# A change to a kernel

A Trainium2 kernel in raw Bass. Each change is traced through the code before it is run; then its result is given, and at the end why.

## The inputs

From the reference program:

~~~python
kernel_name = 'mk_macaron_d1_jaxref_r8_80d7d2'
~~~

The reference program's inputs, by name, type and shape:

~~~text
L0_attn_x: float32 [8, 1024, 128]
L0_attn_Wq: float32 [128, 128]
L0_attn_bq: float32 [128]
L0_attn_Wk: float32 [128, 128]
L0_attn_bk: float32 [128]
L0_attn_Wv: float32 [128, 128]
L0_attn_bv: float32 [128]
L0_attn_Wp: float32 [128, 128]
L0_attn_bp: float32 [128]
L0_ffn_gate_w: float32 [128, 16]
L0_ffn_gate_b: float32 [16]
L0_ffn_w1: float32 [16, 128, 176]
L0_ffn_b1: float32 [16, 176]
L0_ffn_w3: float32 [16, 128, 176]
L0_ffn_b3: float32 [16, 176]
L0_ffn_w2: float32 [16, 176, 128]
L0_ffn_b2: float32 [16, 128]
L0_ffn_sw1: float32 [128, 352]
L0_ffn_sb1: float32 [352]
L0_ffn_sw3: float32 [128, 352]
L0_ffn_sb3: float32 [352]
L0_ffn_sw2: float32 [352, 128]
L0_ffn_sb2: float32 [128]
~~~

## The kernel

This version passes the check below. Parts that the changes do not touch are left out, as marked.

~~~python
from contextlib import ExitStack, contextmanager
import concourse.bass as bass
from concourse import mybir
F32 = mybir.dt.float32
# ... lines 5 to 10 stand in the diff
ds = bass.ds
P = 128
D = 128
HEAD_DIM = 8
E = 16
INTER = 176
UP = 2 * INTER
SH = 352
GROUPS = 8
GT = 8
TILES = GROUPS * GT
TOKENS = TILES * P
K_TOP = 2
SLOT_TILES = TOKENS * K_TOP // P + E
PAIRS = SLOT_TILES // 2
ROW = D + 2
CHUNK = 4
CHUNKS = TILES // CHUNK
FEAT = [(0, 128), (128, 128), (256, 96)]
# ... lines 30 to 36 stand in the diff
def phase(nc):
    sems = []
    def sem(name):
        sems.append(nc.alloc_semaphore(name=name))
        return sems[-1]
# ... lines 42 to 44 left out
def wait(eng, sem, value):
    if not (isinstance(value, int) and value <= 0):
        eng.wait_ge(sem, value)
def build(nc, x, wq, bq, wk, bk, wv, bv, wp, bp, gate_w, gate_b, w1, b1, w3, b3, w2, b2,
          sw1, sb1, sw3, sb3, sw2, sb2, out, xs_dram, ys_dram, resid, x3):
    top = ExitStack()
    with top:
        def sb(name, shape, dt=F32, ctx=top):
            return ctx.enter_context(nc.sbuf_tensor(name, shape, dt))
        def ps(name, shape, ctx, dt=F32):
            return ctx.enter_context(nc.psum_tensor(name, shape, dt))
        def sem(name):
            return top.enter_context(nc.semaphore(name))
        class W:
            pass
        k = W()
        k.w13h, k.w13l = sb("w13h", [P, E * UP], F32R), sb("w13l", [P, E * UP], F32R)
        k.w2hl = sb("w2hl", [A0 + 1, 2, E, 2 * D], F32R)
        k.b13 = sb("b13", [33, E * UP], F32R)
        k.sw13h, k.sw13l = sb("sw13h", [P, 2 * SH], F32R), sb("sw13l", [P, 2 * SH], F32R)
        k.sw2hl = sb("sw2hl", [P, 3, 2 * D], F32R)
        k.sb13 = sb("sb13", [P, 2, 3])
# ... lines 67 to 76 stand in the diff
        k.iota_j = sb("iota_j", [1, SLOT_TILES])
        k.carry = sb("carry", [P, E * TILES])
        k.nhalf = sb("nhalf", [P, GT])
# ... lines 80 to 88 stand in the diff
        x3_v = x3.rearrange("b (p i) d -> p b i d", i=GT)
        ys_v = ys_dram.rearrange("(r c) d -> r (c d)", c=K_TOP)[0:TOKENS, :]
        ys_v = ys_v.rearrange("(b p i) d -> p b i d", i=GT, p=P)
# ... lines 92 to 100 stand in the diff
        combine(nc, k, sb, resid_v, ys_v, out_v)
def fill(eng, k, xs, n):
    rows = xs.rearrange("(a j p) c -> a p j c", j=PADS, p=P)
# ... lines 104 to 168 stand in the diff
                pool.memset(k.carry[:], 1.0).then_inc(base, 1)
                pool.wait_ge(base, 1)
                pool.affine_select(out=k.ident[:], in_=k.ident[:], compare_op=ALU.not_equal,
                                   fill=1.0, base=0, pattern=[[-1, P]], channel_multiplier=1)
                pool.affine_select(out=k.tri[:], in_=k.tri[:], compare_op=ALU.is_ge, fill=0.0,
                                   base=-1, pattern=[[1, P]], channel_multiplier=-1)
# ... lines 175 to 179 left out
                pool.affine_select(out=heads, in_=heads, compare_op=ALU.is_ge, fill=0.0,
                                   base=HEAD_DIM - 1,
                                   pattern=[[HEAD_DIM, D // HEAD_DIM], [0, HEAD_DIM]],
                                   channel_multiplier=-1)
                pool.memset(k.carry[:].rearrange("p (e t) -> p e t", e=E)[:, :, 0:1], 0.0)
                pool.iota(k.iota_e[:], pattern=[[1, E]], base=0, channel_multiplier=0,
                          allow_small_or_imprecise_dtypes=True)
# ... lines 187 to 209 stand in the diff
                    act.dma_start(dst, src).then_inc(small, 16)
# ... lines 211 to 290 stand in the diff
                    if s < 7:
# ... lines 292 to 315 stand in the diff
                        wait(pe, xt_ready, g)
                        for t in range(GT):
# ... lines 318 to 342 stand in the diff
        xs_in = [t(f"xs{r}", [P, CHUNK, D]) for r in range(2)]
        rx = [t(f"rx{r}", [P, CHUNK, D]) for r in range(2)]
# ... lines 345 to 352 stand in the diff
        act_f = [t(f"actf{r}", [P, 512]) for r in range(2)]
        ah, al = (t(s, [P, 3, 512], F32R) for s in ("ah", "al"))
        p_route = ps(f"r{n}_proute", [P, 2, 512], ctx)
# ... lines 356 to 365 stand in the diff
        in_ready = [sem(f"s{n}_in{r}") for r in range(2)]
        rx_ready = [sem(f"s{n}_rx{r}") for r in range(2)]
        stored = [sem(f"s{n}_st{r}") for r in range(2)]
        def steps(eng, step, first=-1, after=1):
            for c in range(first, 2):
                step(c, c)
            with eng.Fori(0, 6) as i:
                step(2, 2 * i + 2)
                step(3, 2 * i + 3)
            for c in range(14, CHUNKS + after):
                step(c, c)
        def turn(c, cv, r):
            return 16 * (c // 2 + 1) if isinstance(cv, int) else 8 * (cv - r) + 16
        def chunk_of(ap, c, cv):
            b = cv // 2 if isinstance(cv, int) else None
            h = c % 2
            if b is None:
                b = (cv - h) // 2
            return ap[:, ds(b, 1), h * CHUNK:(h + 1) * CHUNK].rearrange("p b i d -> p (b i) d")
# ... lines 385 to 402 stand in the diff
            @block.gpsimd
            def _(pool):
                rows = xrow[:, :, D:D + 1].bitcast(I32).rearrange("p (b i) a -> p b (i a)", i=GT)
# ... lines 406 to 411 stand in the diff
                    pool.indirect_dma_start(xs, bass.IndirectOffsetOnAxis(slot[0][:, q:q + 1], 0),
                                            xrow[:, q, :], None).then_inc(sent0, 16)
                pool.wait_ge(sent0, 16 * TILES)
# ... lines 415 to 420 stand in the diff
                for q in range(TILES):
                    pool.indirect_dma_start(xs, bass.IndirectOffsetOnAxis(slot[1][:, q:q + 1], 0),
                                            xrow[:, q, :], None).then_inc(sent1, 16)
                pool.wait_ge(sent1, 16 * TILES)
            @block.vector
            def _(dve):
                links = [0]
                def link(ins):
# ... lines 429 to 468 stand in the diff
                                            tot[:].rearrange("p e t -> p (e t)"), 0.0,
                                            ALU.mult, ALU.add))
                link(dve.tensor_scalar(need[:], incl[:, :, TILES - 1], 63.5, 1.0 / P, ALU.add,
# ... lines 472 to 476 left out
                link(dve.tensor_tensor(incl[:], incl[:], tot[:], ALU.subtract))
                link(dve.scalar_tensor_tensor(
# ... lines 479 to 492 stand in the diff
                                                  texp[:], ALU.is_ge, ALU.add))
                dve.tensor_scalar(k.tile_expert[:], texp[:], float(E - 1), None, ALU.min)
                dve.memset(ah[96:97, 2].bitcast(F32), 1.0)
                dve.memset(al[96:97, 2].bitcast(F32), 0.0)
                def step(c, cv):
                    for f in range(3):
                        m, mv = 3 * c + f, 3 * cv + f
# ... lines 500 to 517 left out
                        if f == 1 and c >= 1:
# ... lines 519 to 526 left out
                            dve.scalar_tensor_tensor(rx[r][:], z[:, :, 0:D], 0.5, rx[r][:],
                                                     ALU.mult, ALU.add).then_inc(outh, 1)
                            dve.wait_ge(outh, cv)
                            dve.scalar_tensor_tensor(ro[r][:], z[:, :, D:2 * D], 0.5, rx[r][:],
                                                     ALU.mult, ALU.add).then_inc(outr, 1)
# ... lines 532 to 541 stand in the diff
                               ).then_inc(tot_done, 1)
                def step(c, cv):
                    for f in range(3):
                        m, mv = 3 * c + f, 3 * cv + f
                        if 0 <= c < CHUNKS:
                            w = FEAT[f][1]
                            act.wait_ge(up, mv + 1)
                            wait(act, aa, mv - 1)
                            act.activation(sil[m % 2][0:w], p_hg[m % 2][0:w, 0], ACT.Silu,
                                           bias=k.sb13[0:w, 0, f:f + 1]).then_inc(silu, 1)
                        if 1 <= m <= 3 * CHUNKS:
                            g, w = (f - 1) % 3, FEAT[(f - 1) % 3][1]
                            act.wait_ge(aa, mv)
                            wait(act, down, mv - 3)
                            act.activation(ah[0:w, g], act_f[(m - 1) % 2][0:w], ACT.Copy
                                           ).then_inc(ahi, 1)
                        if f == 1 and c < CHUNKS - 1:
                            r = (c + 1) % 2
                            act.wait_ge(xpose, cv + 2)
                            wait(act, up, 3 * cv)
                            act.activation(xth[r][:], p_x[:], ACT.Copy).then_inc(hi, 1)
                steps(act, step)
            @block.tensor
            def _(pe):
                def step(c, cv):
                    for f in range(3):
# ... lines 568 to 590 left out
                        if 2 <= m <= 3 * CHUNKS + 1:
# ... lines 592 to 596 left out
                            for q in range(CHUNK):
# ... lines 598 to 601 left out
                                          skip_group_check=True)
                                last = pe.matmul(z[:, o:o + D], al[0:w, g, tok],
# ... lines 604 to 620 stand in the diff
        xin = [sb(f"e{n}_x{r}", [P, 2, ROW], ctx=ctx) for r in range(RING)]
        y = [sb(f"e{n}_y{r}", [P, 2, D], ctx=ctx) for r in range(RING)]
# ... lines 623 to 634 left out
        (xpose, xhi, xlo, up, silu, aa, apose, ahi, alo, down, yhi, yy, passed) = (
            sem(f"e{n}_{s}") for s in names)
        x_in = [sem(f"e{n}_in{r}") for r in range(RING)]
        sent = [sem(f"e{n}_sent{r}") for r in range(RING)]
        rows = xs.rearrange("(j t p) c -> p j t c", t=2, p=P)
        LOOPED = (PAIRS - RING) // RING
        def steps(eng, step, last):
            for j in range(-1, 3):
                step(j, j)
            with eng.Fori(0, LOOPED) as i:
                for u in range(RING):
                    step(3 + u, RING * i + (3 + u))
            for j in range(3 + RING * LOOPED, last):
                step(j, j)
        with nc.Block() as block:
            @block.sync
            def _(sp):
                for r in range(RING):
                    sp.dma_start(xin[r][:], rows[:, r]).then_inc(x_in[r], 16)
                with sp.Fori(1, PAIRS // RING) as i:
                    for r in range(RING):
                        sp.wait_ge(sent[r], 32 * i)
                        sp.dma_start(xin[r][:],
# ... lines 658 to 664 stand in the diff
                with pool.Fori(0, PAIRS // RING) as i:
                    for r in range(RING):
                        pool.wait_ge(yy, RING * i + (r + 1))
                        pool.sem_inc(passed, 1)
# ... lines 669 to 676 left out
            def _(dve):
# ... lines 678 to 680 left out
                def step(j, jv):
# ... lines 682 to 697 left out
                    if 2 <= j:
                        s = (j - 2) % RING
                        dve.wait_ge(yhi, jv - 1)
                        for t in range(2):
                            last = dve.scalar_tensor_tensor(
# ... lines 703 to 810 left out
        rs, x2, x3s = t2("rs", [P, GT, D]), t2("x2", [P, GT, D]), t2("x3", [P, GT, D])
        yt = t2("yt", [P, GT, 2 * D])
        xh, xt = sb("t_xh", [P, GT, D], ctx=ctx), t2("xt", [P, GT * P])
        st, mv = sb("t_st", [P, GT, 6], ctx=ctx), sb("t_mv", [P, GT, 2], ctx=ctx)
        ve, rstd = sb("t_ve", [P, GT], ctx=ctx), sb("t_rstd", [P, GT], ctx=ctx)
# ... lines 816 to 822 left out
        in_ready = [sem(f"t_in{r}") for r in range(2)]
# ... lines 824 to 828 left out
        def steps(eng, step):
            for g in (-1, 0, 1):
                step(g, g)
            with eng.Fori(0, 2) as i:
                step(2, 2 * i + 2)
                step(3, 2 * i + 3)
            step(6, 6)
            step(7, 7)
        def turn(g, gv, r):
            return 16 * (g // 2 + 1) if isinstance(gv, int) else 8 * (gv - r) + 16
# ... lines 839 to 843 left out
                def step(g, gv):
                    r = (g + 1) % 2
                    if g < 7:
                        wait(sp, s["x2r"], gv)
                        sp.dma_start(rs[r][:], group(resid, gv + 1)).then_inc(in_ready[r], 16)
                        sp.dma_start(yt[r][:], group(ys, gv + 1)).then_inc(in_ready[r], 16)
                    if g >= 1:
                        sp.wait_ge(s["x3r"], gv)
                        sp.dma_start(group(x3, gv - 1), x3s[(g - 1) % 2][:]
                                     ).then_inc(stored[(g - 1) % 2], 16)
# ... lines 854 to 860 left out
                def step(g, gv):
                    if g < 7:
                        r = (g + 1) % 2
                        pool.wait_ge(in_ready[r], 2 * (turn(g + 1, gv if isinstance(gv, int)
                                                            else gv + 1, r)))
                        wait(pool, s["x3r"], gv)
                        pool.tensor_tensor(x2[r][:], yt[r][:, :, 0:D], yt[r][:, :, D:2 * D],
                                           ALU.add).then_inc(s["ysum"], 1)
                        pool.wait_ge(s["var"], gv + 2)
                        pool.tensor_tensor(rstd[:], ve[:], k.nhalf[:], ALU.pow
                                           ).then_inc(s["rstds"], 1)
# ... lines 872 to 885 left out
                        dve.sem_inc(s["passed"], 1)
# ... lines 887 to 1009 left out
        rs = [sb(f"c_rs{r}", [P, GT, D], ctx=ctx) for r in range(GROUPS)]
        yt = [sb(f"c_yt{r}", [P, GT, 2 * D], ctx=ctx) for r in range(4)]
        in_ready = [sem(f"c_in{r}") for r in range(GROUPS)]
# ... lines 1013 to 1039 left out
def kernel(**inputs):
# ... lines 1041 to 1045 left out
    for name in INS:
        a = np.ascontiguousarray(inputs["L0_" + name])
        arrays["in_" + name] = a
        args.append(nc.dram_tensor("in_" + name, a.shape, mybir.dt.from_np(a.dtype),
                                   kind="ExternalInput").ap())
    shape = [GROUPS, GT * P, D]
    args.append(nc.dram_tensor("out", shape, F32, kind="ExternalOutput").ap())
    xs = [nc.dram_tensor(f"xs{n}", [SLOT_TILES * P, ROW], F32).ap() for n in range(2)]
    ys = nc.dram_tensor("ys", [TOKENS * K_TOP + PADS * P, D], F32).ap()
    resid = nc.dram_tensor("resid", shape, F32).ap()
# ... lines 1056 to 1059 left out
~~~

## The check

Each version is built for the chip and then run in the instruction-level simulator with its race detector on. The run must end, and the outputs must be finite and agree with the reference within bounds. A version can fail by a data race, a semaphore race, a deadlock, NaN or inf, wrong values, a read of memory that it has not written, or a refusal by the build. The simulator fills memory that was never written with NaN and refuses most reads of bytes that still belong to an earlier tile. The race detector takes semaphore waits and drains, with what follows from them, as order. Queue order serves between TensorE's matmuls and transposes, except in the row-tile case below; on another engine it does not order a compute instruction's write after an earlier compute instruction's read, whatever the distance. It also counts as data races, when nothing orders them, two engines on one PSUM bank and 32-partition quadrant, reads included; two matmuls from different row tiles of one tiling mode into one bank and quadrant; and two Pool instructions in which different Q7 cores both read or both write the same 16 partitions, the cores being counted from each operand's start partition. A wait on an engine's compute instruction covers its earlier compute instructions. Most reads of SBUF or PSUM bytes last written under another tensor's name are refused, padding included.

## Change 1, to the kernel above

~~~diff
--- before.py
+++ after.py
@@ -5,6 +5,7 @@
 F32R = mybir.dt.float32r
 BF16 = mybir.dt.bfloat16
 I32 = mybir.dt.int32
+U32 = mybir.dt.uint32
 ACT = mybir.ActivationFunctionType
 ALU = mybir.AluOpType
 AX = mybir.AxisListType.X
@@ -30,7 +31,7 @@
 A0 = 96
 A1 = INTER - A0
 EPS = 1e-5
-RING = 6
+RING = 8
 PADS = 2 * RING
 MAGIC = float(3 << 22)
 @contextmanager
@@ -67,10 +68,9 @@
         k.wq, k.wkv, k.wp = sb("wq_s", [P, D]), sb("wkv_s", [P, 2 * D]), sb("wp_s", [P, D])
         k.bkvp = sb("bkvp", [33, 3 * D], F32R)
         k.bq = sb("bq_s", [P, 1])
-        k.gw, k.gb = sb("gw_s", [P, E]), sb("gb_s", [1, E])
+        k.gw, k.gb = sb("gw_s", [P, E]), sb("gb_s", [P, E])
         k.ident = sb("ident", [P, P])
         k.onesr = sb("onesr", [33, P], F32R)
-        k.ones1 = sb("ones1", [1, P])
         k.tri, k.onesb = sb("tri", [P, P], BF16), sb("onesb", [P, P], BF16)
         k.blockdiag = sb("blockdiag", [P, P])
         k.iota_e, k.ones_e = sb("iota_e", [P, E]), sb("ones_e", [P, E])
@@ -80,9 +80,9 @@
         k.tile_expert = sb("tile_expert", [1, SLOT_TILES], I32)
         k.pads = sb("pads", [P, PADS, ROW])
         k.s_fill = [sem("fill0"), sem("fill1")]
-        k.xs2 = xs_dram[1]
+        k.xs = xs_dram
         setup(nc, k, sb, ps, xs_dram, wq, bq, wk, bk, wv, bv, wp, bp, gate_w, gate_b,
-              w1, b1, w3, b3, w2, b2, sw1, sb1, sw3, sb3, sw2, sb2)
+              sw1, sb1, sw3, sb3, sw2, sb2)
         x_v = x.rearrange("b (p i) d -> p b i d", i=GT)
         out_v = out.rearrange("b (p i) d -> p b i d", i=GT)
         resid_v = resid.rearrange("b (p i) d -> p b i d", i=GT)
@@ -92,9 +92,14 @@
         for n, src in enumerate((x_v, x3_v)):
             with ExitStack() as ctx:
                 xrow = sb(f"xrow{n}", [P, TILES, ROW], ctx=ctx)
-                logits = sb(f"logits{n}", [P, TILES * E], ctx=ctx)
-                norm_and_gate(nc, k, sb, ps, n, src, xrow, logits)
-                route_and_share(nc, k, sb, ps, n, src, xrow, logits, xs_dram[n], resid_v)
+                r_ = W()
+                r_.onehot = [sb(f"onehot{n}{q}", [P, TILES, E], BF16, ctx) for q in range(K_TOP)]
+                r_.mask = sb(f"mask{n}", [P, TILES, E], BF16, ctx)
+                r_.ssum, r_.second = (sb(f"{m}{n}", [P, TILES], ctx=ctx)
+                                      for m in ("ssum", "second"))
+                norm_and_gate(nc, k, sb, ps, n, src, xrow, r_,
+                              (w1, b1, w3, b3, w2, b2) if n == 0 else None)
+                route_and_share(nc, k, sb, ps, n, src, xrow, r_, xs_dram[n], resid_v)
             experts(nc, k, sb, ps, n, xs_dram[n], ys_dram)
             if n == 0:
                 attention(nc, k, sb, ps, resid_v, ys_v, x3_v)
@@ -104,65 +109,45 @@
     for a in range(SLOT_TILES // PADS):
         eng.dma_start(rows[a], k.pads[:]).then_inc(k.s_fill[n], 16)
 def setup(nc, k, sb, ps, xs_dram, wq, bq, wk, bk, wv, bv, wp, bp, gate_w, gate_b,
-          w1, b1, w3, b3, w2, b2, sw1, sb1, sw3, sb3, sw2, sb2):
+          sw1, sb1, sw3, sb3, sw2, sb2):
     with phase(nc) as sem, ExitStack() as ctx:
-        raw13 = sb("raw13", [P, E, UP], ctx=ctx)
-        raw2 = sb("raw2", [A0 + 1, 2, E, D], ctx=ctx)
-        rawb = sb("rawb", [33, E, UP], ctx=ctx)
         raws13 = sb("raws13", [P, 2 * SH], ctx=ctx)
         raws2 = sb("raws2", [P, 3, D], ctx=ctx)
         rawa = sb("rawa", [33, 3 * D], ctx=ctx)
         zeroed, loaded, small = sem("su_zeroed"), sem("su_loaded"), sem("su_small")
-        hi, lo, built, base = sem("su_hi"), sem("su_lo"), sem("su_built"), sem("su_base")
-        pads_ready = sem("su_pads")
+        hi, built, base = sem("su_hi"), sem("su_built"), sem("su_base")
         halves = [
-            (raw13[:].rearrange("p e n -> p (e n)"), k.w13h[:], k.w13l[:]),
-            (raw2[:, 0], k.w2hl[:, 0, :, 0:D], k.w2hl[:, 0, :, D:2 * D]),
-            (raw2[0:A0, 1], k.w2hl[0:A0, 1, :, 0:D], k.w2hl[0:A0, 1, :, D:2 * D]),
             (raws13[:], k.sw13h[:], k.sw13l[:]),
             (raws2[:, 0:2], k.sw2hl[:, 0:2, 0:D], k.sw2hl[:, 0:2, D:2 * D]),
             (raws2[0:97, 2], k.sw2hl[0:97, 2, 0:D], k.sw2hl[0:97, 2, D:2 * D]),
         ]
-        bias_hi = [(rawb[:].rearrange("p e n -> p (e n)"), k.b13), (rawa[:], k.bkvp)]
         loads = [
-            (raw13[:, :, 0:INTER], w1.rearrange("e d n -> d e n")),
-            (raw13[:, :, INTER:UP], w3.rearrange("e d n -> d e n")),
-            (raw2[0:A0, 0], w2[:, 0:A0, :].rearrange("e k d -> k e d")),
-            (raw2[2 * A0 - INTER:A0, 1], w2[:, A0:INTER, :].rearrange("e k d -> k e d")),
-            (raw2[A0:A0 + 1, 0], b2.rearrange("(a e) d -> a e d", a=1)),
             (raws13[:, 0:SH], sw1), (raws13[:, SH:2 * SH], sw3),
             (raws2[:, 0:2], sw2[0:256, :].rearrange("(c p) d -> p c d", p=P)),
             (raws2[0:96, 2], sw2[256:SH, :]),
             (raws2[96:97, 2], sb2.rearrange("(a n) -> a n", a=1)),
         ]
         for r in (0, 32):
-            loads += [(rawb[r:r + 1, :, 0:INTER], b1.rearrange("(a e) n -> a e n", a=1)),
-                      (rawb[r:r + 1, :, INTER:UP], b3.rearrange("(a e) n -> a e n", a=1))]
             loads += [(rawa[r:r + 1, m * D:(m + 1) * D], b.rearrange("(a n) -> a n", a=1))
                       for m, b in enumerate((bk, bv, bp))]
-        smalls = [(k.wq[:], wq), (k.wkv[:, 0:D], wk), (k.wkv[:, D:2 * D], wv), (k.wp[:], wp),
-                  (k.bq[:], bq.rearrange("(p a) -> p a", a=1)), (k.gw[:], gate_w),
-                  (k.gb[:], gate_b.rearrange("(a n) -> a n", a=1))]
+        smalls = [(k.gw[:], gate_w), (k.gb[:], gate_b.partition_broadcast(P)),
+                  (k.wq[:], wq), (k.wkv[:, 0:D], wk), (k.wkv[:, D:2 * D], wv), (k.wp[:], wp),
+                  (k.bq[:], bq.rearrange("(p a) -> p a", a=1))]
         for m, b in enumerate((sb1, sb3)):
             smalls += [(k.sb13[0:w, m, f:f + 1], b[o:o + w].rearrange("(p a) -> p a", a=1))
                        for f, (o, w) in enumerate(FEAT)]
         with nc.Block() as block:
             @block.sync
             def _(sp):
-                sp.wait_ge(zeroed, 3)
+                sp.wait_ge(zeroed, 1)
                 for dst, src in loads:
                     sp.dma_start(dst, src).then_inc(loaded, 16)
-                sp.wait_ge(pads_ready, 1)
-                fill(sp, k, xs_dram[0], 0)
-                sp.wait_ge(k.s_fill[0], 16 * SLOT_TILES // PADS)
-                sp.wait_ge(small, 16 * len(smalls))
             @block.gpsimd
             def _(pool):
                 pool.memset(k.ident[:], 0.0)
                 pool.memset(k.tri[:], 1.0)
                 pool.memset(k.blockdiag[:], 1.0)
                 pool.memset(k.onesb[:], 1.0)
-                pool.memset(k.ones1[:], 1.0)
                 pool.memset(k.ones_e[:], 1.0)
                 pool.memset(k.nhalf[:], -0.5)
                 pool.memset(k.pads[:], 0.0)
@@ -187,23 +172,17 @@
                 pool.iota(k.iota_j[:], pattern=[[1, SLOT_TILES]], base=0, channel_multiplier=0,
                           allow_small_or_imprecise_dtypes=True)
                 pool.iota(k.pads[:, :, D:D + 1].bitcast(I32).rearrange("p j a -> p (j a)"),
-                          pattern=[[P, PADS]], base=TOKENS * K_TOP,
-                          channel_multiplier=1).then_inc(pads_ready, 1)
+                          pattern=[[P, PADS]], base=TOKENS * K_TOP, channel_multiplier=1)
             @block.vector
             def _(dve):
+                dve.memset(rawa[:], 0.0).then_inc(zeroed, 1)
                 dve.memset(k.onesr[:].bitcast(F32), 1.0)
-                dve.memset(rawb[:], 0.0).then_inc(zeroed, 1)
-                dve.memset(rawa[:], 0.0).then_inc(zeroed, 1)
-                dve.memset(raw2[0:32, 1], 0.0).then_inc(zeroed, 1)
                 for m, (raw, h, l) in enumerate(halves):
                     dve.wait_ge(hi, m + 1)
                     dve.tensor_tensor(l, raw, h.bitcast(F32), ALU.subtract)
-                for m, (raw, b) in enumerate(bias_hi):
-                    dve.wait_ge(hi, len(halves) + m + 1)
-                    dve.tensor_tensor(raw[32:33], raw[32:33], b[32:33].bitcast(F32),
-                                      ALU.subtract).then_inc(lo, 1)
-                    dve.wait_ge(lo, m + 1)
-                    dve.tensor_copy(b[32:33], raw[32:33])
+                dve.wait_ge(hi, len(halves) + 1)
+                dve.tensor_tensor(k.bkvp[32:33], rawa[32:33], k.bkvp[32:33].bitcast(F32),
+                                  ALU.subtract)
             @block.scalar
             def _(act):
                 for dst, src in smalls:
@@ -211,80 +190,172 @@
                 act.wait_ge(loaded, 16 * len(loads))
                 for raw, h, _l in halves:
                     act.activation(h, raw, ACT.Copy).then_inc(hi, 1)
-                for raw, b in bias_hi:
-                    act.activation(b[:], raw, ACT.Copy).then_inc(hi, 1)
-def norm_and_gate(nc, k, sb, ps, n, src, xrow, logits):
+                act.activation(k.bkvp[:], rawa[:], ACT.Copy).then_inc(hi, 1)
+                act.wait_ge(small, 16 * len(smalls))
+def norm_and_gate(nc, k, sb, ps, n, src, xrow, r_, weights):
     with phase(nc) as sem, ExitStack() as ctx:
         xg = [sb(f"a{n}_xg{r}", [P, GT, D], ctx=ctx) for r in range(2)]
         xh = [sb(f"a{n}_xh{r}", [P, GT, D], ctx=ctx) for r in range(2)]
         xt = [sb(f"a{n}_xt{r}", [P, GT * P], ctx=ctx) for r in range(2)]
         st = sb(f"a{n}_st", [P, GT, 6], ctx=ctx)
-        mv = [sb(f"a{n}_mv{r}", [P, GT, 2], ctx=ctx) for r in range(2)]
-        ve = [sb(f"a{n}_ve{r}", [P, GT], ctx=ctx) for r in range(2)]
+        mv, ve = sb(f"a{n}_mv", [P, GT, 2], ctx=ctx), sb(f"a{n}_ve", [P, GT], ctx=ctx)
         rs = [sb(f"a{n}_rs{r}", [P, GT], ctx=ctx) for r in range(2)]
+        nm = [sb(f"a{n}_nm{r}", [P, GT], ctx=ctx) for r in range(2)]
+        lgt, dev, ex = (sb(f"a{n}_{m}", [P, GT, E], ctx=ctx) for m in ("lgt", "dev", "ex"))
+        m8, i8 = sb(f"a{n}_m8", [P, GT, 8], ctx=ctx), sb(f"a{n}_i8", [P, GT, 8], U32, ctx)
+        idx = sb(f"a{n}_idx", [P, GT, 2], ctx=ctx)
         pt = [ps(f"a{n}_pt{r}", [P, GT * P], ctx) for r in range(2)]
         pl = [ps(f"a{n}_pl{r}", [P, 512], ctx) for r in range(2)]
+        if weights:
+            w1, b1, w3, b3, w2, b2 = weights
+            raw13 = [sb(f"raw13{r}", [P, 2, UP], ctx=ctx) for r in range(2)]
+            raw2 = [sb(f"raw2{r}", [A0 + 1, 2, 2, D], ctx=ctx) for r in range(2)]
+            rawb = [sb(f"rawb{r}", [33, 2, UP], ctx=ctx) for r in range(2)]
         in_ready = [sem(f"a{n}_in{r}") for r in range(2)]
-        stats, aggr, var, rstd = (sem(f"a{n}_{s}") for s in ("stats", "aggr", "var", "rstd"))
-        passed = sem(f"a{n}_passed")
-        xh_ready, kept, xpose = (sem(f"a{n}_{s}") for s in ("xh", "kept", "xpose"))
-        xt_ready, gate, lg = (sem(f"a{n}_{s}") for s in ("xt", "gate", "lg"))
+        kept = [sem(f"a{n}_kept{r}") for r in range(2)]
+        w_in = [sem(f"a{n}_win{r}") for r in range(2)]
+        names = ("stats", "aggr", "var", "rstd", "nmr", "passed", "xh", "xpose", "xt", "gate",
+                 "lgr", "maxed", "found", "idxr", "onehots", "devr", "exr", "summed", "whi",
+                 "wlo", "blo", "zeroed")
+        (stats, aggr, var, rstd, nmr, passed, xh_ready, xpose, xt_ready, gate, lg_ready, maxed,
+         found, idx_ready, onehots, dev_ready, ex_ready, summed, whi, wlo, blo, zeroed) = (
+            sem(f"a{n}_{s}") for s in names)
         def steps(eng, step):
-            step(-1, -1)
-            step(0, 0)
-            step(1, 1)
+            for g in (-1, 0, 1):
+                step(g, g)
             with eng.Fori(0, 2) as i:
                 step(2, 2 * i + 2)
                 step(3, 2 * i + 3)
-            step(6, 6)
-            step(7, 7)
+            for g in (6, 7, 8):
+                step(g, g)
+        def turn(s, g, r):
+            return 16 * (s // 2 + 1) if isinstance(g, int) else 8 * (g - r) + 16
+        def wslices(r, g):
+            es = ds(2 * g, 2)
+            w13h, w13l = (w[:, ds(2 * g * UP, 2 * UP)] for w in (k.w13h, k.w13l))
+            out = [(raw13[r][:].rearrange("p e n -> p (e n)"), w13h, w13l)]
+            for c, rows in ((0, A0 + 1), (1, A0)):
+                out.append((raw2[r][0:rows, c], k.w2hl[0:rows, c, es, 0:D],
+                            k.w2hl[0:rows, c, es, D:2 * D]))
+            return out
         with nc.Block() as block:
             @block.sync
             def _(sp):
-                def load(r, g):
-                    wait(sp, xh_ready, g - 1)
-                    sp.dma_start(xg[r][:], src[:, ds(g, 1)].rearrange("p b i d -> p (b i) d")
-                                 ).then_inc(in_ready[r], 16)
-                load(0, 0)
-                load(1, 1)
-                with sp.Fori(1, 4) as i:
-                    load(0, 2 * i)
-                    load(1, 2 * i + 1)
+                def load(s, g):
+                    sp.dma_start(xg[s % 2][:], src[:, ds(g, 1)].rearrange("p b i d -> p (b i) d")
+                                 ).then_inc(in_ready[s % 2], 16)
+                def load_weights(s, g):
+                    r, es = s % 2, ds(2 * g, 2)
+                    wait(sp, wlo, g - 1)
+                    wait(sp, blo, g - 1)
+                    parts = [
+                        (raw13[r][:, :, 0:INTER], w1[es].rearrange("e d n -> d e n")),
+                        (raw13[r][:, :, INTER:UP], w3[es].rearrange("e d n -> d e n")),
+                        (raw2[r][0:A0, 0], w2[es, 0:A0, :].rearrange("e k d -> k e d")),
+                        (raw2[r][2 * A0 - INTER:A0, 1],
+                         w2[es, A0:INTER, :].rearrange("e k d -> k e d")),
+                        (raw2[r][A0:A0 + 1, 0], b2[es].rearrange("(a e) d -> a e d", a=1))]
+                    for row in (0, 32):
+                        parts += [
+                            (rawb[r][row:row + 1, :, 0:INTER],
+                             b1[es].rearrange("(a e) n -> a e n", a=1)),
+                            (rawb[r][row:row + 1, :, INTER:UP],
+                             b3[es].rearrange("(a e) n -> a e n", a=1))]
+                    for dst, part in parts:
+                        sp.dma_start(dst, part).then_inc(w_in[r], 16)
+                def step(s, g):
+                    if s < 0:
+                        load(0, 0)
+                        load(1, 1)
+                        if weights:
+                            sp.wait_ge(zeroed, 1)
+                            load_weights(0, 0)
+                            load_weights(1, 1)
+                    elif s < 8:
+                        sp.wait_ge(xh_ready, g + 1)
+                        sp.dma_start(xrow[:, ds(g * GT, GT), 0:D], xh[s % 2][:]
+                                     ).then_inc(kept[s % 2], 16)
+                        if s < 6:
+                            load(s, g + 2)
+                            if weights:
+                                load_weights(s, g + 2)
+                steps(sp, step)
+                for r in range(2):
+                    sp.wait_ge(kept[r], 16 * GROUPS // 2)
             @block.vector
             def _(dve):
+                if weights:
+                    for r in range(2):
+                        dve.memset(rawb[r][:], 0.0)
+                        last = dve.memset(raw2[r][0:32, 1], 0.0)
+                    last.then_inc(zeroed, 1)
                 def step(s, g):
                     if s < 7:
                         r = (s + 1) % 2
-                        dve.wait_ge(in_ready[r], 16 * ((s + 1) // 2 + 1) if isinstance(g, int)
-                                    else 8 * (g + 1 - r) + 16)
+                        dve.wait_ge(in_ready[r], turn(s + 1, g if isinstance(g, int) else g + 1,
+                                                      r))
                         for t in range(GT):
                             last = dve.bn_stats(st[:, t], xg[r][:, t])
                         last.then_inc(stats, 1)
                         dve.wait_ge(stats, g + 2)
-                        wait(dve, xh_ready, g)
                         dve.sem_inc(passed, 1)
                         for t in range(GT):
-                            last = dve.bn_aggr(mv[r][:, t], st[:, t])
+                            last = dve.bn_aggr(mv[:, t], st[:, t])
                         last.then_inc(aggr, 1)
                         dve.wait_ge(aggr, g + 2)
-                        dve.tensor_scalar(ve[r][:], mv[r][:, :, 1], EPS, None, ALU.add
+                        dve.tensor_scalar(ve[:], mv[:, :, 1], EPS, None, ALU.add
                                           ).then_inc(var, 1)
-                    if s >= 0:
-                        r = s % 2
-                        dve.wait_ge(rstd, g + 1)
-                        wait(dve, xpose, g - 1)
-                        wait(dve, kept, g - 1)
+                    if s >= 1:
+                        h = ds((g - 1) * GT, GT)
+                        dve.wait_ge(gate, g)
+                        dve.tensor_tensor(
+                            lgt[:], pl[(s - 1) % 2][:, 0:GT * E].rearrange("p (t e) -> p t e",
+                                                                           e=E),
+                            k.gb[:].unsqueeze(1).to_broadcast([P, GT, E]), ALU.add
+                            ).then_inc(lg_ready, 1)
+                        dve.wait_ge(lg_ready, g)
+                        dve.sem_inc(passed, 1)
                         for t in range(GT):
-                            last = dve.tensor_scalar(xh[r][:, t], xg[r][:, t], mv[r][:, t, 0:1],
-                                                     rs[r][:, t:t + 1], ALU.subtract, ALU.mult)
-                        last.then_inc(xh_ready, 1)
+                            last = dve.max(m8[:, t], lgt[:, t])
+                        last.then_inc(maxed, 1)
+                        dve.wait_ge(maxed, g)
+                        dve.sem_inc(passed, 1)
+                        for t in range(GT):
+                            last = dve.max_index(i8[:, t], m8[:, t], lgt[:, t])
+                        last.then_inc(found, 1)
+                        wait(dve, ex_ready, g - 1)
+                        dve.tensor_tensor(dev[:], lgt[:],
+                                          m8[:, :, 0:1].to_broadcast([P, GT, E]), ALU.subtract
+                                          ).then_inc(dev_ready, 1)
+                        dve.tensor_tensor(r_.second[:, h], m8[:, :, 1], m8[:, :, 0],
+                                          ALU.subtract)
+                        dve.wait_ge(found, g)
+                        dve.tensor_copy(idx[:], i8[:, :, 0:2]).then_inc(idx_ready, 1)
+                    if s < 7:
+                        dve.wait_ge(rstd, g + 2)
+                        dve.scalar_tensor_tensor(nm[(s + 1) % 2][:], mv[:, :, 0], -1.0,
+                                                 rs[(s + 1) % 2][:], ALU.mult, ALU.mult
+                                                 ).then_inc(nmr, 1)
                     if s >= 1:
-                        dve.wait_ge(gate, g)
-                        dve.tensor_copy(logits[:, ds((g - 1) * (GT * E), GT * E)],
-                                        pl[(s - 1) % 2][:, 0:GT * E]).then_inc(lg, 1)
+                        h = ds((g - 1) * GT, GT)
+                        iota = k.iota_e[:].unsqueeze(1).to_broadcast([P, GT, E])
+                        dve.wait_ge(idx_ready, g)
+                        for q, oh in enumerate(r_.onehot):
+                            last = dve.tensor_tensor(
+                                oh[:, h], iota, idx[:, :, q:q + 1].to_broadcast([P, GT, E]),
+                                ALU.is_equal)
+                        last.then_inc(onehots, 1)
+                        dve.wait_ge(onehots, g)
+                        dve.tensor_tensor(r_.mask[:, h], r_.onehot[0][:, h], r_.onehot[1][:, h],
+                                          ALU.add)
+                        dve.wait_ge(ex_ready, g)
+                        dve.reduce_sum(r_.ssum[:, h], ex[:], AX).then_inc(summed, 1)
+                    if weights and 0 <= s < 8:
+                        dve.wait_ge(whi, g + 1)
+                        b = k.b13[32:33, ds(2 * g * UP, 2 * UP)]
+                        dve.tensor_tensor(b, rawb[s % 2][32:33].rearrange("p e n -> p (e n)"),
+                                          b.bitcast(F32), ALU.subtract).then_inc(blo, 1)
                 steps(dve, step)
-                dve.wait_ge(gate, 8)
-                dve.tensor_copy(logits[:, 7 * GT * E:], pl[1][:, 0:GT * E]).then_inc(lg, 1)
             @block.gpsimd
             def _(pool):
                 def step(s, g):
@@ -292,24 +363,59 @@
                         r = (s + 1) % 2
                         pool.wait_ge(var, g + 2)
                         wait(pool, xh_ready, g)
-                        pool.tensor_tensor(rs[r][:], ve[r][:], k.nhalf[:], ALU.pow
+                        pool.tensor_tensor(rs[r][:], ve[:], k.nhalf[:], ALU.pow
                                            ).then_inc(rstd, 1)
-                    if s >= 0:
-                        pool.wait_ge(xh_ready, g + 1)
-                        pool.tensor_copy(xrow[:, ds(g * GT, GT), 0:D], xh[s % 2][:]
-                                         ).then_inc(kept, 1)
+                    if weights and 0 <= s < 8:
+                        pool.wait_ge(whi, g + 1)
+                        for raw, h, l in wslices(s % 2, g):
+                            last = pool.tensor_tensor(l, raw, h.bitcast(F32), ALU.subtract)
+                        last.then_inc(wlo, 1)
                 steps(pool, step)
             @block.scalar
             def _(act):
+                if weights:
+                    fill(act, k, k.xs[0], 0)
                 def step(s, g):
-                    if s >= 0:
+                    if 0 <= s < 8:
                         act.wait_ge(xpose, g + 1)
                         wait(act, gate, g - 1)
                         act.activation(xt[s % 2][:], pt[s % 2][:], ACT.Copy).then_inc(xt_ready, 1)
+                    if s < 7:
+                        r = (s + 1) % 2
+                        act.wait_ge(nmr, g + 2)
+                        wait(act, xpose, g)
+                        if s >= 1:
+                            act.wait_ge(kept[r], turn(s + 1, g if isinstance(g, int) else g + 1,
+                                                      r) - 16)
+                        for t in range(GT):
+                            last = act.activation(xh[r][:, t], xg[r][:, t], ACT.Identity,
+                                                  bias=nm[r][:, t:t + 1], scale=rs[r][:, t:t + 1])
+                        last.then_inc(xh_ready, 1)
+                    if s >= 1:
+                        act.wait_ge(dev_ready, g)
+                        wait(act, summed, g - 1)
+                        act.activation(ex[:], dev[:], ACT.Exp).then_inc(ex_ready, 1)
+                    if weights and 0 <= s < 8:
+                        r = s % 2
+                        act.wait_ge(w_in[r], 9 * turn(s, g, r))
+                        for raw, h, _l in wslices(r, g):
+                            act.activation(h, raw, ACT.Copy)
+                        act.activation(k.b13[:, ds(2 * g * UP, 2 * UP)],
+                                       rawb[r][:].rearrange("p e n -> p (e n)"), ACT.Copy
+                                       ).then_inc(whi, 1)
                 steps(act, step)
             @block.tensor
             def _(pe):
                 def step(s, g):
+                    if 0 <= s < 8:
+                        r = s % 2
+                        pe.wait_ge(xt_ready, g + 1)
+                        wait(pe, lg_ready, g - 1)
+                        for t in range(GT):
+                            last = pe.matmul(pl[r][:, t * E:(t + 1) * E],
+                                             xt[r][:, t * P:(t + 1) * P], k.gw[:], start=True,
+                                             stop=True)
+                        last.then_inc(gate, 1)
                     if s < 7:
                         r = (s + 1) % 2
                         pe.wait_ge(xh_ready, g + 2)
@@ -318,25 +424,15 @@
                             last = pe.transpose(pt[r][:, t * P:(t + 1) * P], xh[r][:, t],
                                                 k.ident[:])
                         last.then_inc(xpose, 1)
-                    if s >= 0:
-                        r = s % 2
-                        pe.wait_ge(xt_ready, g + 1)
-                        wait(pe, lg, g - 1)
-                        for t in range(GT):
-                            o = pl[r][:, t * E:(t + 1) * E]
-                            pe.matmul(o, xt[r][:, t * P:(t + 1) * P], k.gw[:], start=True,
-                                      stop=False)
-                            last = pe.matmul(o, k.ones1[:], k.gb[:], start=False, stop=True)
-                        last.then_inc(gate, 1)
                 steps(pe, step)
-def route_and_share(nc, k, sb, ps, n, src, xrow, logits, xs, resid):
+def route_and_share(nc, k, sb, ps, n, src, xrow, r_, xs, resid):
     N = TILES * E
     with phase(nc) as sem, ExitStack() as ctx:
         def t(name, shape, dt=F32):
             return sb(f"r{n}_{name}", shape, dt, ctx)
-        mask = t("mask", [P, N], BF16)
-        mx, mx2, ix, ssum, wtop, wsec = (t(s, [P, TILES]) for s in
-                                         ("mx", "mx2", "ix", "ssum", "wtop", "wsec"))
+        mask = r_.mask[:].rearrange("p t e -> p (t e)")
+        rec, wtop, wsec = (t(s, [P, TILES]) for s in ("rec", "wtop", "wsec"))
+        mx = [t(f"mx{q}", [P, TILES]) for q in range(K_TOP)]
         slot = [t(f"slot{q}", [P, TILES], I32) for q in range(K_TOP)]
         need, ends, starts = (t(s, [P, E]) for s in ("need", "ends", "starts"))
         texp = t("texp", [1, SLOT_TILES])
@@ -345,8 +441,7 @@
         ro = [t(f"ro{r}", [P, CHUNK, D]) for r in range(2)]
         xth = [t(f"xth{r}", [P, 512], F32R) for r in range(2)]
         with ExitStack() as early:
-            dev, oh1, oh2, tmp = (sb(f"r{n}_{s}", [P, TILES, E], F32, early)
-                                  for s in ("dev", "oh1", "oh2", "tmp"))
+            tmp, prod = (sb(f"r{n}_{s}", [P, TILES, E], F32, early) for s in ("tmp", "prod"))
             tot, incl = (sb(f"r{n}_{s}", [P, E, TILES], F32, early) for s in ("tot", "incl"))
         xtl = [t(f"xtl{r}", [P, 512], F32R) for r in range(2)]
         sil = [t(f"sil{r}", [P, 512]) for r in range(2)]
@@ -356,10 +451,10 @@
         p_x = ps(f"r{n}_px", [P, 512], ctx)
         p_hg = [ps(f"r{n}_phg{r}", [P, 2, 512], ctx) for r in range(2)]
         p_z = p_route
-        names = ("chain", "dev_ready", "exp_done", "mask_ready", "tot_mm", "tot_done", "pre_mm",
-                 "slots_ready", "w_ready", "sent0", "payload", "sent1", "mx2_ready", "expsec")
-        (chain, dev_ready, exp_done, mask_ready, tot_mm, tot_done, pre_mm, slots_ready, w_ready,
-         sent0, payload, sent1, mx2_ready, expsec) = (sem(f"r{n}_{s}") for s in names)
+        names = ("chain", "tot_mm", "tot_done", "pre_mm", "pre_used", "slots_ready", "w_ready",
+                 "sent0", "payload", "sent1", "exp2")
+        (chain, tot_mm, tot_done, pre_mm, pre_used, slots_ready, w_ready, sent0, payload, sent1,
+         exp2) = (sem(f"r{n}_{s}") for s in names)
         names = ("xpose", "hi", "lo", "up", "silu", "aa", "ahi", "alo", "down", "outr", "outh")
         (xpose, hi, lo, up, silu, aa, ahi, alo, down, outr, outh) = (
             sem(f"s{n}_{s}") for s in names)
@@ -385,18 +480,22 @@
         with nc.Block() as block:
             @block.sync
             def _(sp):
+                def load_x(c, cv):
+                    sp.dma_start(xs_in[c % 2][:], xrow[:, ds(cv * CHUNK, CHUNK), 0:D]
+                                 ).then_inc(in_ready[c % 2], 16)
                 def step(c, cv):
                     r = c % 2
+                    if c < CHUNKS - 1:
+                        wait(sp, xpose, cv)
+                        load_x(c + 1, cv + 1)
                     if c < CHUNKS:
-                        wait(sp, xpose, cv - 1)
-                        sp.dma_start(xs_in[r][:], xrow[:, ds(cv * CHUNK, CHUNK), 0:D]
-                                     ).then_inc(in_ready[r], 16)
                         wait(sp, outr, cv - 1)
                         sp.dma_start(rx[r][:], chunk_of(src, c, cv)).then_inc(rx_ready[r], 16)
                     if c >= 2:
                         wait(sp, outr, cv - 1)
                         sp.dma_start(chunk_of(resid, c, cv - 2), ro[r][:]
                                      ).then_inc(stored[r], 16)
+                load_x(0, 0)
                 steps(sp, step, first=0, after=2)
                 for r in range(2):
                     sp.wait_ge(stored[r], 16 * CHUNKS // 2)
@@ -406,6 +505,7 @@
                 pool.iota(rows, pattern=[[2 * GT * P, GROUPS], [2, GT]], base=0,
                           channel_multiplier=2 * GT).then_inc(payload, 1)
                 pool.wait_ge(w_ready, 1)
+                pool.wait_ge(k.s_fill[n], 16 * SLOT_TILES // PADS)
                 pool.wait_ge(slots_ready, 1)
                 pool.wait_ge(payload, 1)
                 for q in range(TILES):
@@ -415,6 +515,7 @@
                 pool.iota(rows, pattern=[[2 * GT * P, GROUPS], [2, GT]], base=1,
                           channel_multiplier=2 * GT).then_inc(payload, 1)
                 pool.wait_ge(w_ready, 2)
+                pool.wait_ge(slots_ready, 2)
                 pool.tensor_copy(xrow[:, :, D + 1:D + 2], wsec[:].unsqueeze(2)
                                  ).then_inc(payload, 1)
                 pool.wait_ge(payload, 3)
@@ -429,40 +530,12 @@
                     links[0] += 1
                     ins.then_inc(chain, 1)
                     dve.wait_ge(chain, links[0])
-                def over_e(a):
-                    return a.unsqueeze(2).to_broadcast([P, TILES, E])
-                def over_t(a):
-                    return a.unsqueeze(1).to_broadcast([P, TILES, E])
-                lg = logits[:].rearrange("p (t e) -> p t e", e=E)
                 by_te = incl[:].rearrange("p e t -> p t e")
-                link(dve.reduce_max(mx[:], lg, AX))
-                dve.tensor_tensor(dev[:], lg, over_e(mx[:]), ALU.subtract).then_inc(dev_ready, 1)
-                dve.wait_ge(dev_ready, 1)
-                def first_of(val, hit, best):
-                    if best is None:
-                        link(dve.tensor_scalar(hit[:], val[:], 0.0, None, ALU.is_equal))
-                    else:
-                        link(dve.tensor_tensor(hit[:], val[:], over_e(best[:]), ALU.is_equal))
-                    link(dve.scalar_tensor_tensor(hit[:], hit[:], -64.0, over_t(k.iota_e[:]),
-                                                  ALU.mult, ALU.add))
-                    link(dve.tensor_reduce(ix[:], hit[:], AX, ALU.min))
-                    link(dve.tensor_scalar(ix[:], ix[:], 64.0, None, ALU.add))
-                    link(dve.tensor_tensor(hit[:], over_t(k.iota_e[:]), over_e(ix[:]),
-                                           ALU.is_equal))
-                first_of(dev, oh1, None)
-                link(dve.scalar_tensor_tensor(tmp[:], oh1[:], -3e38, dev[:], ALU.mult, ALU.add))
-                dve.reduce_max(mx2[:], tmp[:], AX).then_inc(mx2_ready, 1)
-                dve.wait_ge(mx2_ready, 1)
-                first_of(tmp, oh2, mx2)
-                dve.tensor_tensor(mask[:].rearrange("p (t e) -> p t e", e=E), oh1[:], oh2[:],
-                                  ALU.add).then_inc(mask_ready, 1)
-                dve.wait_ge(exp_done, 1)
-                link(dve.reduce_sum(ssum[:], dev[:], AX))
-                link(dve.reciprocal(ssum[:], ssum[:]))
-                dve.tensor_scalar(xrow[:, :, D + 1:D + 2], ssum[:].unsqueeze(2), 0.5, None,
+                link(dve.reciprocal(rec[:], r_.ssum[:]))
+                dve.tensor_scalar(xrow[:, :, D + 1:D + 2], rec[:].unsqueeze(2), 0.5, None,
                                   ALU.mult).then_inc(w_ready, 1)
-                dve.wait_ge(expsec, 1)
-                dve.scalar_tensor_tensor(wsec[:], ssum[:], 0.5, wtop[:], ALU.mult, ALU.mult
+                dve.wait_ge(exp2, 1)
+                dve.scalar_tensor_tensor(wsec[:], rec[:], 0.5, wtop[:], ALU.mult, ALU.mult
                                          ).then_inc(w_ready, 1)
                 dve.wait_ge(tot_done, 1)
                 link(dve.tensor_tensor_scan(incl[:].rearrange("p e t -> p (e t)"), k.carry[:],
@@ -479,14 +552,13 @@
                     incl[:], starts[:].unsqueeze(2).to_broadcast([P, E, TILES]), float(P),
                     incl[:], ALU.mult, ALU.add))
                 dve.wait_ge(pre_mm, 1)
-                link(dve.tensor_tensor(tmp[:], p_route[:].rearrange("p a (t e) -> p (a t) e", e=E),
-                                       by_te, ALU.add))
-                link(dve.tensor_tensor(oh1[:], oh1[:], tmp[:], ALU.mult))
-                dve.tensor_tensor(oh2[:], oh2[:], tmp[:], ALU.mult)
-                link(dve.reduce_sum(mx[:], oh1[:], AX))
-                link(dve.reduce_sum(mx2[:], oh2[:], AX))
-                dve.tensor_copy(slot[0][:], mx[:])
-                dve.tensor_copy(slot[1][:], mx2[:]).then_inc(slots_ready, 1)
+                dve.tensor_tensor(tmp[:], p_hg[1][:].rearrange("p a (t e) -> p (a t) e", e=E),
+                                  by_te, ALU.add).then_inc(pre_used, 1)
+                dve.wait_ge(pre_used, 1)
+                for q in range(K_TOP):
+                    link(dve.tensor_tensor(prod[:], r_.onehot[q][:], tmp[:], ALU.mult))
+                    link(dve.reduce_sum(mx[q][:], prod[:], AX))
+                    dve.tensor_copy(slot[q][:], mx[q][:]).then_inc(slots_ready, 1)
                 link(dve.memset(texp[:], 0.0))
                 for e in range(E):
                     link(dve.scalar_tensor_tensor(texp[:], k.iota_j[:], ends[0:1, e:e + 1],
@@ -532,10 +604,7 @@
                 steps(dve, step)
             @block.scalar
             def _(act):
-                act.wait_ge(dev_ready, 1)
-                act.wait_ge(mx2_ready, 1)
-                act.activation(dev[:], dev[:], ACT.Exp).then_inc(exp_done, 1)
-                act.activation(wtop[:], mx2[:], ACT.Exp).then_inc(expsec, 1)
+                act.activation(wtop[:], r_.second[:], ACT.Exp).then_inc(exp2, 1)
                 act.wait_ge(tot_mm, 1)
                 act.activation(tot[:].rearrange("p e t -> p t e"),
                                p_route[:].rearrange("p a (t e) -> p (a t) e", e=E), ACT.Copy
@@ -604,17 +673,17 @@
                                                  k.sw2hl[0:w, g, 0:D], start=False, stop=g == 2,
                                                  skip_group_check=True)
                             last.then_inc(down, 1)
-                step(-1, -1)
-                pe.wait_ge(mask_ready, 1)
                 for h in range(2):
                     last = pe.matmul(p_route[:, h], k.onesb[:], mask[:, h * 512:(h + 1) * 512],
                                      start=True, stop=True)
                 last.then_inc(tot_mm, 1)
-                pe.wait_ge(tot_done, 1)
                 for h in range(2):
-                    last = pe.matmul(p_route[:, h], k.tri[:], mask[:, h * 512:(h + 1) * 512],
+                    last = pe.matmul(p_hg[1][:, h], k.tri[:], mask[:, h * 512:(h + 1) * 512],
                                      start=True, stop=True)
                 last.then_inc(pre_mm, 1)
+                step(-1, -1)
+                pe.wait_ge(tot_done, 1)
+                pe.wait_ge(pre_used, 1)
                 steps(pe, step, first=0)
 def experts(nc, k, sb, ps, n, xs, ys):
     with phase(nc) as sem, ExitStack() as ctx:
@@ -658,7 +727,7 @@
                                      rows[:, ds(RING * i + r, 1)].rearrange(
                                          "p j t c -> p (j t) c")).then_inc(x_in[r], 16)
                 if n == 0:
-                    fill(sp, k, k.xs2, 1)
+                    fill(sp, k, k.xs[1], 1)
                     sp.wait_ge(k.s_fill[1], 16 * SLOT_TILES // PADS)
             @block.gpsimd
             def _(pool):
~~~

### Trace

1. Hunks in order.
 - Dtype `U32` is added.
 - `RING` goes 6→8, so `PADS` goes 12→16.
 - `k.gb` becomes [P, E] and `ones1` goes.
 - `k.xs` replaces `k.xs2`. Expert weights leave `setup`.
 - `r_` holds two bf16 one-hots, `mask`, `ssum` and `second`, and `logits` goes.
 - `setup` drops raw13/raw2/rawb and the fill.
 - `norm_and_gate` splits weights in slices of two experts. ACT now forms `xh`, SP copies it to `xrow`, and DVE runs bias, max, max_index and one-hots.
 - `route_and_share` takes its prefix matmul in `p_hg[1]`, has a smaller `early`, prefetches with `load_x`, and gets two `slots_ready` increments and a pool wait on `s_fill`.
 - `experts` fills `k.xs[1]`.

2. Ring counts. SLOT_TILES = 8192·2/128+16 = 144 and PAIRS = 72. 144/16 = 9 fills, so `s_fill` reaches 144 and the wait asks 16·144//16 = 144. 72/8 = 9 rounds exactly. LOOPED = 8 covers j = 3..66, and the tail starts at 67. (3+u)%8 matches the looped j mod 8. `ys` has PADS·P spare rows, and the iota writes TOKENS·2 + P·j + p, which stays inside. The expert step bodies are mostly left out.

3. SBUF bytes per partition, persistent tensors.
 - w13h/l 45056, w2hl 32768, b13 22528, sw13 5632, sw2hl 3072, sb13 24.
 - wq/wkv/wp 2048, bkvp 1536, bq 4, gw/gb 128, ident 512, onesr 512, tri/onesb 512, blockdiag 512, iota_e/ones_e 128.
 - iota_j 576, carry 4096, nhalf 32, tile_expert 576, pads 16·130·4 = 8320.
 - The sum is 128572, about 128600 with rounding.
 - xrow 33280 + one-hots 4096 + mask 2048 + 512 = 39936.

4. Does either phase overflow?
 - Norm: xg, xh and xt take 24576, small tiles 2528, raws 5632+4096+5632 = 15360. The total is about 211000.
 - Route: 2560 of smalls, 16384 for xs_in/rx/ro/xth, and 24576 for xtl, sil, actf, ah, al (larger than `early`'s 16384). The total is about 212056.
 - The Trainium skill puts usable space at 224−16, about 208 KiB. Some 800 bytes remain, which is tight but fits.
 - PSUM: norm uses 4+2 banks, route 2+1+4 = 7.

5. Setup. `rawa` is zeroed, `zeroed` reaches 1, then SP loads. `hi` reaches 3 for the halves and 4 for bkvp. DVE waits `len(halves) + 1` = 4 before the in-place subtract on row 32, with both inputs starting at partition 32. The removed `small` wait is now ACT's. `pads` is memset before `pool.wait_ge(base, 1)`, so its iota is ordered, and the later reader sits in another block.

6. Is `xg` overwritten early? `load(s, g + 2)` follows `sp.wait_ge(xh_ready, g + 1)`. ACT's xh follows nmr, which follows bn_stats. Closed.

7. `xh` on ACT. For group g+1 the waits are `xpose` ≥ g and kept. s=1: 16·(2//2+1)−16 = 16, group 0 copied. s=2, g=2: r=1, 8·(3−1)+16−16 = 16, group 1 copied. s=6: r=1, 16·4−16 = 48, groups 1, 3 and 5. Each matches. At the end SP waits 64 on both kept semaphores, so `xrow` is complete.

8. Single `mv`, `ve`, `st`. Can bn_aggr overwrite `mv` before nm's read of the previous group ends? `dve.wait_ge(stats, g + 2)` waits on an instruction issued after that nm, so it covers it. `st` is covered by the previous `aggr` wait. `ve` was read by Pool, and DVE waited `rstd` ≥ g+1 in the previous step. `rs` is rewritten after `var` (behind nm) and `xh_ready` ≥ g. `nm` is rewritten after in_ready, whose load followed xh_ready ≥ g.

9. Top-k chain. lgt is written after `gate` ≥ g, and its old readers precede the `onehots` wait of the step before, which also holds for s=7 and 8 where no stats wait exists. max follows lg_ready, max_index follows maxed, dev follows maxed and ex_ready ≥ g−1, idx follows found, one-hots follow idx_ready. mask follows the onehots wait. ssum follows ex_ready, and ACT rewrites ex only after summed ≥ g−1. The arithmetic is dev = l − top and second = m8[1] − m8[0], giving the same softmax weights. max takes 16 values, and the U32 index is cast to F32. Nothing is left open here.

10. PE/PSUM. Writing pl[r] waits lg_ready ≥ g−1, that is group g−2 read. pt[r] waits xt_ready ≥ g. xt reuse waits gate ≥ g−1. The other parity lies in other banks, so no bank is shared by two engines at once.

11. Weight slices. There are 5+4 = 9 DMAs. The threshold is 9·16 for s=0; for s=2, g=2 it is 9·(8·2+16) = 288, two turns; for s=7 it is 576. A reload for g+2 waits wlo and blo ≥ g+1, which cover ACT, Pool and DVE reads. Rows 0..15 of raw2 chunk 1 are zeroed, and rows 16..95 loaded. rawb rows other than 0 and 32 stay zero. Both zeroings precede `zeroed`. Pool operands all start at partition 0, so the Q7 cores keep their own partitions. b13 row 32 is corrected after `whi`.

12. Is there a cycle? DVE step g waits ex_ready g, from ACT step g after nmr g+2, which DVE issues earlier in the step. Pool's rstd g+2 stands behind its weight work of step g−1, needing only ACT step g−1. DVE's whi g+1 is ACT's last item of step g, and ACT then waits on nothing later from DVE. SP step g waits wlo g+1; load(g+2) is issued before that. Step 8 needs dev_ready 8 and gate 8, both produced. No cycle.

13. Route. `p_hg[1]` is read by DVE before `pre_used`, and PE waits it and tot_done before step 0. xtl overlays tmp, sil overlays prod, actf overlays tot, ah overlays incl: the readers are linked on DVE, and ACT's sil needs `up`, which comes after DVE's main steps begin. prod is reused after a link. slot[1] is protected by `slots_ready` ≥ 2.

14. `load_x(c+1)` waits xpose ≥ c, so chunk c−1 is transposed from that parity. PE transposed it in step c−2, so no circle arises. c=15 loads nothing. Pool waits `s_fill` before scattering into xs, which closes the fill against scatter race. For n=1 the value is already 144 from experts 0.

15. Forecast. No fault survives in the printed lines. The riskiest new access is bn_aggr into the now single `mv`, closed by `dve.wait_ge(stats, g + 2)`. The remaining risks are the roughly 800 bytes of SBUF slack and unprinted expert code under RING = 8. The version should pass.

Verdict before the run: it passes the check (chance of passing: 79 in 100).

### Result

The version passed the check.

## Why change 1 passed

A near version failed with a data race:

~~~text
RaceCondition: Serialization hazard (Pool instruction with Q7 core 2 reading SBUF partitions 32-47 then Pool instruction with Q7 core 0 reading SBUF partitions 32-47): the earlier instruction is Pool instruction #26 and engine Pool is only synchronized with Pool instructions through #23 when the current instruction issues; two Q7 cores both reading, or both writing, the same 16 SBUF partitions at the same time can corrupt data and hang the Pool engine (seen on trn2 hardware). Make the Pool engine wait for the earlier instruction's completion before it issues the current one.
Earlier instruction:
[cut]
~~~

From that version to this one:

~~~diff
--- before.py
+++ after.py
@@ -217,7 +217,7 @@
         names = ("stats", "aggr", "var", "rstd", "nmr", "passed", "xh", "xpose", "xt", "gate",
                  "lgr", "maxed", "found", "idxr", "onehots", "devr", "exr", "summed", "whi",
-                 "wlo", "zeroed")
+                 "wlo", "blo", "zeroed")
         (stats, aggr, var, rstd, nmr, passed, xh_ready, xpose, xt_ready, gate, lg_ready, maxed,
-         found, idx_ready, onehots, dev_ready, ex_ready, summed, whi, wlo, zeroed) = (
+         found, idx_ready, onehots, dev_ready, ex_ready, summed, whi, wlo, blo, zeroed) = (
             sem(f"a{n}_{s}") for s in names)
         def steps(eng, step):
@@ -248,4 +248,5 @@
                     r, es = s % 2, ds(2 * g, 2)
                     wait(sp, wlo, g - 1)
+                    wait(sp, blo, g - 1)
                     parts = [
                         (raw13[r][:, :, 0:INTER], w1[es].rearrange("e d n -> d e n")),
@@ -350,4 +351,9 @@
                         dve.wait_ge(ex_ready, g)
                         dve.reduce_sum(r_.ssum[:, h], ex[:], AX).then_inc(summed, 1)
+                    if weights and 0 <= s < 8:
+                        dve.wait_ge(whi, g + 1)
+                        b = k.b13[32:33, ds(2 * g * UP, 2 * UP)]
+                        dve.tensor_tensor(b, rawb[s % 2][32:33].rearrange("p e n -> p (e n)"),
+                                          b.bitcast(F32), ALU.subtract).then_inc(blo, 1)
                 steps(dve, step)
             @block.gpsimd
@@ -363,8 +369,6 @@
                         pool.wait_ge(whi, g + 1)
                         for raw, h, l in wslices(s % 2, g):
-                            pool.tensor_tensor(l, raw, h.bitcast(F32), ALU.subtract)
-                        b = k.b13[32:33, ds(2 * g * UP, 2 * UP)]
-                        pool.tensor_tensor(b, rawb[s % 2][32:33].rearrange("p e n -> p (e n)"),
-                                           b.bitcast(F32), ALU.subtract).then_inc(wlo, 1)
+                            last = pool.tensor_tensor(l, raw, h.bitcast(F32), ALU.subtract)
+                        last.then_inc(wlo, 1)
                 steps(pool, step)
             @block.scalar
~~~

The easiest place to break was the bias residual of the expert weights, which works on partition 32 alone. Here the only weight work Pool runs is `last = pool.tensor_tensor(l, raw, h.bitcast(F32), ALU.subtract)` over `wslices`, whose operands all start at partition 0. Each Q7 core therefore keeps its own 16 partitions from one slice to the next.

In the near version Pool also did the subtract on `k.b13[32:33, ...]` and `rawb[s % 2][32:33]`, right after those slices and with no wait between them. Cores are counted from the operand's start partition, so core 0 reads partition 32 there, while core 2 reads partitions 32-47 of a slice. That is the pair of cores in the message. The rule is the checker's, stated in the message, which also says the hazard was seen on trn2 hardware.

The passing version moves the subtract to DVE. `dve.wait_ge(whi, g + 1)` orders it after ACT's rounding, and both SBUF inputs start at partition 32, so in one quadrant. Since `wlo` no longer covers this reader, `.then_inc(blo, 1)` and `wait(sp, blo, g - 1)` hold back the reload of `rawb`. Dropping only that wait is not run.

The trace in hindsight. The forecast was right. Step 11 decided it: Pool operands start at partition 0, DVE corrects row 32 after `whi`, and reloads wait for `wlo` and `blo`. Recounting gives 128572 bytes of persistent tensors, about 211000 in the norm phase and about 212050 in the route phase, under about 212,800. The weight thresholds are 144, 288, 432 and 576. Step 15 ranks `mv` as the riskiest access; it is closed as stated, but the near run shows that the partition-32 subtract was the tighter place. The pass settles for the check the doubts about SBUF slack and `RING = 8`. Step 2 on the experts, the overlay writers in step 13 and the transpose position in step 14 rest partly on left-out lines.

To carry over. When elementwise work moves to Pool, compare the start partitions of neighbouring Pool instructions with no wait between them, since a one-row operand at partition 32 puts core 0 on partitions that core 2 serves for operands starting at 0. When such work moves to another engine instead, make the buffer's reload wait cover its reads there too, as `blo` does here.
